# A change to a kernel

A Trainium2 kernel in raw Bass. Each change is traced through the code before it is run; then its result is given, and at the end why.

## The inputs

From the reference program:

~~~python
kernel_name = 'mk_cond_resid_d2_seqx_r4_64bf8c'
~~~

The reference program's inputs, by name, type and shape:

~~~text
x: float32 [16, 256, 512]
cond_2048: float32 [16, 512]
L0_cond_W_emb: float32 [512, 1024]
L0_cond_b_emb: float32 [1024]
L0_cond_g_norm: float32 [512]
L0_cond_W_qkv: float32 [512, 1536]
L0_cond_g_q: float32 [32]
L0_cond_g_k: float32 [32]
L0_cond_W_out: float32 [512, 512]
L1_cond_W_ih: float32 [512, 1536]
L1_cond_W_hh: float32 [512, 1536]
L1_cond_b_ih: float32 [1536]
L1_cond_b_hh: float32 [1536]
~~~

## The kernel

This version passes the check below. Parts that the changes do not touch are left out, as marked.

~~~python
from contextlib import ExitStack
import concourse.bass as bass
from concourse import mybir
F32 = mybir.dt.float32
F32R = mybir.dt.float32r
BF16 = mybir.dt.bfloat16
ALU = mybir.AluOpType
ACT = mybir.ActivationFunctionType
AXX = mybir.AxisListType.X
NB = 16
T = 256
D = 512
NH = 16
DH = 32
KC = 4
# ... lines 16 to 47 stand in the diff
def pieces(t):
    for k in range(START[t], START[t + 1]):
        tt, p = 2 + k // (3 * GP), k % (3 * GP)
        yield tt, p // GP, p % GP, p == 20 and tt + 1 < NT
def nth(b, i, g):
    return 4 * b + 2 * (1 - g) + i
def cond_resid_kernel(nc, x, cond, W_emb, b_emb, g_norm, W_qkv, g_q, g_k, W_out, W_ih, W_hh, b_ih, b_hh, out):
    gscr = nc.dram_tensor("gscr", [NT, 128, 4, 3, 128], F32, kind="Internal").ap()
    xscr = nc.dram_tensor("xscr", [T, NB, D], F32, kind="Internal").ap()
    with ExitStack() as ctx:
        arena = ctx.enter_context(nc.sbuf_tensor("arena", [128, SPACE // 4], F32))
        base = [ADDR]
        def sb(name, shape, dt=F32):
            n = 2 if dt == BF16 else 4
            for k in shape[1:]:
                n *= k
            h = nc.alloc_sbuf_tensor_at(name, shape, dt, offset=base[0])
            base[0] += (n + 31) // 32 * 32
            assert base[0] <= ADDR + SPACE, name
            return h[:]
        ident = sb("ident", [128, 128])
# ... lines 69 to 72 left out
        ssx = sb("ssx", [128, 2])
        msx = sb("msx", [128, 2])
        rx = sb("rx", [128, 2])
        ssq = sb("ssq", [128, 2, NH])
# ... lines 77 to 93 stand in the diff
        xf = sb("xf", [128, 2, T])
        xh = [sb(f"xh{e}", [128, KC, T], F32R) for e in range(2)]
        xl = [sb(f"xl{e}", [128, KC, T], F32R) for e in range(2)]
        a_xb = base[0]
        xb = sb("xb", [128, 2, D])
        raw = sb("raw", [128, 2, D])
        a_wo = base[0]
        wo_h = sb("wo_h", [128, KC, D], F32R)
        a_wl = base[0]
        wo_l = sb("wo_l", [128, KC, D], F32R)
        a_oh = base[0]
        oh = sb("oh", [128, KC, T], F32R)
        ol = sb("ol", [128, KC, T], F32R)
        xres = sb("xres", [128, D])
        x1s = sb("x1s", [128, D])
        xsq = sb("xsq", [128, D])
        a_V = base[0]
        V = sb("V", [128, 2, 2, D])
# ... lines 112 to 120 stand in the diff
        cnat = sb("cnat", [NB, D])
        vnat = sb("vnat", [14, 128])
        condT = sb("condT", [128, KC, 32])
        E2 = sb("E2", [128, 2, NB])
        E = sb("E", [128, NB])
        assert base[0] <= a_qk
        base[0] = a_oh
        bhh = sb("bhh", [128, 3 * D])
        base[0] = a_wl
        wout = sb("wout", [128, KC, D])
        base[0] = a_w
# ... lines 132 to 135 left out
        assert base[0] <= a_wi
        base[0] = a_qk
# ... lines 138 to 140 left out
        assert base[0] <= a_xb
        base[0] = a_wo
        nat1 = sb("nat1", [128, 3, D])
        assert base[0] <= a_wo + 16384
        nat = [nat0, nat1]
        GI = [GI0, GI1]
        base[0] = a_V
        outG = sb("outG", [128, 2, ST, 128])
        assert base[0] <= a_sq
        base[0] = a_P
        v_rz, v_v, v_w, v_n, v_c, v_h = (sb(f"v{k}", [128, 2, 128 if k == 0 else 64]) for k in range(6))
        base[0] = a_sq
        hG = sb("hG", [128, 2, 128])
        hT = sb("hT", [128, 128])
        x1n1 = sb("x1n1", [128, D])
# ... lines 156 to 165 stand in the diff
        whg = whh.rearrange("p c (g n) -> p c g n", g=3)
        def sem(name):
            return ctx.enter_context(nc.semaphore(name))
        s_x, s_xr, s_lcd, s_lc, s_lwe, s_lwo, s_bl = (
            sem(n) for n in ("x", "xres", "cond", "consts", "wemb", "wout", "biases"))
        s_lw = {g: sem(f"wqkv{g}") for g in range(3)}
        s_id, s_cT, s_cTs, s_vn, s_vT, s_cp, s_cd, s_ca, s_ss, s_aff, s_ws, s_wsd, s_woh, s_wi, s_bias = (
            sem(n) for n in ("ident", "cond_turned", "cond_kept", "consts_turned", "consts_kept", "cond_proj", "cond_low", "cond_high", "ss", "aff", "wq_high",
                             "wq_low", "wo_high", "wo_low", "bias_sum"))
        s_ssx, s_rx, s_xs, s_xT, s_xn, s_xh, s_xlo = (
            sem(n) for n in ("x_squares", "x_rsqrt", "x_scaled", "x_turned", "x_affine", "x_high", "x_low"))
        s_qkv, s_sq, s_red, s_rq, s_nrm, s_qT, s_v = (
            sem(n) for n in ("projected", "squared", "reduced", "rsqrt", "normed", "turned", "v_kept"))
        s_S, s_mx, s_ex, s_ri, s_rb, s_P, s_pa, s_pd, s_rT, s_pv, s_o, s_oh, s_ol, s_op = (
            sem(n) for n in ("scores", "maxima", "exps", "recips", "recips_wide", "p_turned", "p_low", "p_high", "recips_turned",
                             "pv", "o", "o_high", "o_low", "out_proj"))
        s_ev = {6: sem("bank6_empty"), 7: sem("bank7_empty")}
# ... lines 183 to 191 left out
        def emptied(eng, piece):
            eng.wait_ge(s_ev[BANK[piece]], EMPTIED[piece])
# ... lines 194 to 197 left out
        def _(sp):
            x_v = xscr.rearrange("(t s) b d -> t (s b) d", s=ST)
            x_j = xscr.rearrange("(t s) b (j f) -> t j b s f", s=ST, j=4)
            def load_x(b):
                if b:
                    sp.wait_ge(s_xT, 2 * b)
                sp.dma_start(xb, x[b].rearrange("(i p) d -> p i d", p=128)).then_inc(s_x, 16)
# ... lines 205 to 247 left out
            sp.dma_start(bias, b_ih.rearrange("(o n) -> o n", o=1).to_broadcast([128, 3 * D])).then_inc(s_bl, 16)
            sp.dma_start(bhh, b_hh.rearrange("(o n) -> o n", o=1).to_broadcast([128, 3 * D])).then_inc(s_bl, 16)
            for b in range(NB):
# ... lines 251 to 263 left out
                if b == NB - 1:
                    sp.wait_ge(s_qkv, 6 * NB)
                    sp.wait_ge(s_bz, 1)
                    for j in range(4):
                        sp.dma_start(BN[32 * j:32 * j + 32, :], b_hh[2 * D + 128 * j:2 * D + 128 * j + 128]
                                     .rearrange("(o n) -> o n", o=1).to_broadcast([32, 128])).then_inc(s_bb, 16)
# ... lines 270 to 326 left out
        def _(pe):
            def bank_free(piece):
                if EMPTIED[piece] > 1:
                    pe.wait_ge(s_ev[BANK[piece]], EMPTIED[piece] - 1)
                else:
                    pe.wait_ge(s_aff, 2)
            def x_transpose(b, half, bank):
                v = ps[:, bank, :].rearrange("p (c t) -> p c t", c=2)
                pe.wait_ge(s_xs, 2 * b + 2)
                for k in range(2):
                    for i in range(2):
                        c = 2 * half + k
                        last = pe.transpose(v[:, k, 128 * i:128 * i + 128], xb[:, i, 128 * c:128 * c + 128], ident)
                last.then_inc(s_xT, 1)
            def project(b, i, g, bank, between=None):
# ... lines 342 to 345 left out
                if b:
                    pe.wait_ge(s_xlo, 2 * b + 2)
                for c in range(KC):
                    if b == 0 and c < 3:
                        pe.wait_ge(s_xlo, 1 if c < 2 else 2)
                        pe.wait_ge(s_wsd, (3, 1 if c == 0 else 2, 4)[g])
                    if c == KC - 1 and between:
                        between()
                    for k, (xp, wp) in enumerate(((xh[e2], wqh), (xl[e2], wqh), (xh[e2], wql))):
                        last = pe.matmul(pB, xp[:, c, m], wp[:, c, n], start=(c == 0 and k == 0), stop=(c == KC - 1 and k == 2))
                last.then_inc(s_qkv, 1)
            def turn(b, i, g, bank):
                r = i
                v = ps[:, bank, :].rearrange("p (c t) -> p c t", c=KC)
                pe.wait_ge(s_nrm, nth(b, i, g) + 1)
# ... lines 361 to 419 stand in the diff
                last.then_inc(s_op, 1)
            def turn_x1(tt, bank):
                v = bank.rearrange("p (c t) -> p c t", c=KC)
                pe.wait_ge(s_xl[tt % 2], 16 * (tt // 2 + 1))
                if tt:
                    pe.wait_ge(s_1c, tt)
                for c in range(KC):
                    last = pe.transpose(v[:, c, :], x1n[tt % 2][:, 128 * c:128 * c + 128], ident)
                last.then_inc(s_1T, 1)
            pe.wait_ge(s_lcd, 16)
            pe.wait_ge(s_id, 2)
            for c in range(KC):
                last = pe.transpose(pM[:, NB * c:NB * c + NB], cnat[:, 128 * c:128 * c + 128], ident[0:NB, 0:NB])
            last.then_inc(s_cT, 1)
            pe.wait_ge(s_cTs, 1)
            pe.wait_ge(s_lwe, 16)
            for h in range(2):
                for c in range(KC):
                    last = pe.matmul(ps[32 * c:32 * c + 32, 4 + h, :], condT[:, c, :], wemb[:, c, D * h:D * h + D],
                                     start=True, stop=True)
                last.then_inc(s_cp, 1)
            pe.wait_ge(s_lc, 160)
            pe.transpose(pM[:, 128:142], vnat, ident[0:14, 0:14]).then_inc(s_vn, 1)
            pe.wait_ge(s_cTs, 3)
            for m in range(2 * KC):
                if m % KC == 0:
                    pe.wait_ge((s_cd, s_ca)[m // KC], 1)
                last = pe.matmul(pss[:, m, :], V[:, 1, m // KC, 128 * (m % KC):128 * (m % KC) + 128], E, start=True, stop=True)
            last.then_inc(s_ss, 1)
# ... lines 449 to 455 left out
            turn(0, 1, 1, 1)
            for half in range(2):
                bank_free(("rows", 1, half))
                x_transpose(1, half, BANK["rows", 1, half])
            def turn_first_q():
                pe.wait_ge(s_qk0[1], 1)
                turn(0, 0, 0, 0)
            project(0, 1, 2, 5, turn_first_q)
            def passed(piece, between=None):
                kind, *a = piece
                bank_free(piece)
                if kind == "project":
                    project(*a, BANK[piece], between and (lambda: passed(between)))
                elif kind == "turn":
                    turn(*a, BANK[piece])
# ... lines 471 to 508 stand in the diff
                    pe.matmul(ps[:, q, 0:192], ident, GI0[:, 0, 0:3, 64 * q:64 * q + 64], start=True, stop=False,
                              skip_group_check=True)
            def gate_piece(tt, g, k):
                G = 3 * tt + g
                half, c = k // KC, k % KC
                n = slice(256 * half, 256 * half + 256)
# ... lines 515 to 520 left out
                for j in range(4):
                    q = slice(32 * j, 32 * j + 32)
                    last = pe.matmul(F[G % 2][q, n], x1T[:, tt % 2, c, q], wih[:, c, g * D + 256 * half:g * D + 256 * half + 256],
                                     start=(c == 0), stop=(c == KC - 1), skip_group_check=True)
# ... lines 525 to 531 stand in the diff
                for g in range(3):
                    for k in range(GP):
                        gate_piece(tt, g, k)
                turn_x1(tt + 1, F[2])
            first_seed()
            for t in range(T):
                for q, c in ((0, 0), (0, 1), (1, 0), (0, 2), (0, 3), (1, 1), (1, 2), (1, 3)):
# ... lines 539 to 544 left out
                    elif (q, c) == (1, 0) and t:
# ... lines 546 to 548 left out
                    for j in range(4):
                        last = pe.matmul(ps[32 * j:32 * j + 32, q, 0:192], hT[:, 32 * c:32 * c + 32],
                                         whg[:, c, :, 128 * j + 64 * q:128 * j + 64 * q + 64],
                                         start=False, stop=(c == KC - 1), skip_group_check=True)
                    if c == KC - 1:
                        last.then_inc(s_sum[q], 1)
# ... lines 555 to 559 left out
        def _(v):
            def x_scale(b):
                v.wait_ge(s_rx, 2 * b + 2)
                for i in range(2):
                    v.tensor_scalar(xb[:, i, :], xb[:, i, :], rx[:, i:i + 1], None, ALU.mult).then_inc(s_xs, 1)
            def affine(b, half, bank):
                r = ps[:, bank, :].rearrange("p (c t) -> p c t", c=2)
                xo = xf1 if b < 2 and half else xf
                v.wait_ge(s_xT, 2 * b + half + 1)
                if b == 0 and half == 0:
                    v.wait_ge(s_aff, 5)
                if b:
                    v.wait_ge(s_xlo, 2 * b + half if b > 1 else half + 1)
                for k in range(2):
                    c = 2 * half + k
                    done = v.tensor_scalar(xo[:, k, :], r[:, k, :], Aff[:, c, b:b + 1], Shf[:, c, b:b + 1], ALU.mult, ALU.add)
                done.then_inc(*((s_ev[bank], 1) if b else (s_xn, 1)))
            def squares(b, i, g):
                k = nth(b, i, g)
                v.wait_ge(s_sq, k + 1)
                if k >= 2:
                    v.wait_ge(s_rq, 2 * (k - 1))
                v.tensor_reduce(ssq[:, i, :], sq[:, i, :].rearrange("p (h d) -> p h d", d=DH), AXX, ALU.add).then_inc(s_red, 1)
            def normalize(b, i, g):
                k = nth(b, i, g)
                rv = raw[:, i, :].rearrange("p (h d) -> p h d", d=DH)
                src = rv if k > 2 else ps[:, 2 + k, :].rearrange("p (h d) -> p h d", d=DH)
                if k == 2:
                    v.wait_ge(s_qT, 1)
                v.wait_ge(s_rq, 2 * k + 2)
                v.tensor_tensor(rv, src, rq[:, i, :].unsqueeze(2).to_broadcast([128, NH, DH]), ALU.mult).then_inc(s_nrm, 1)
            def keep_turned_k(i):
                v.wait_ge(s_qT, i + 1)
                v.tensor_copy(kT[0][:, i, :, :], ps[:, i, :].rearrange("p (c t) -> p c t", c=KC)).then_inc(s_qk0[1], 1)
            def wq_low(k, g, c0, c1):
                n = slice(g * D, (g + 1) * D)
# ... lines 596 to 621 stand in the diff
                if i:
                    v.wait_ge(s_xo[0], 16 * (b + 1))
                elif b:
                    v.wait_ge(s_xo[1], 16 * b)
                v.tensor_tensor(x1s, ps[:, BANK["out", b, i], :], xres, ALU.add).then_inc(s_ev[BANK["out", b, i]], 1)
            def keep_gate(tt, g, bank):
# ... lines 628 to 631 left out
                elif tt >= 2 and g == 0:
                    v.wait_ge(s_st[e2], 48 * (tt // 2))
                v.tensor_tensor(nat[e2][:, g, :], bank, bias[:, g * D:(g + 1) * D], ALU.add).then_inc(s_gb, 1)
# ... lines 635 to 637 left out
            v.tensor_tensor(E2, ident[:, 0:64].rearrange("p (a b) -> p a b", b=32)[:, :, 0:NB],
                            ident[:, 64:128].rearrange("p (a b) -> p a b", b=32)[:, :, 0:NB], ALU.add).then_inc(s_cTs, 1)
# ... lines 640 to 642 left out
            v.tensor_copy(V[:, 1, 0, :], ps[:, 4, :]).then_inc(s_cd, 1)
# ... lines 644 to 649 left out
            v.tensor_tensor(Aff, pss[:, 0:KC, :], vT[:, 0:KC].unsqueeze(2).to_broadcast([128, KC, NB]), ALU.add).then_inc(s_aff, 1)
            v.tensor_tensor(Shf, pss[:, KC:2 * KC, :], vT[:, KC:2 * KC].unsqueeze(2).to_broadcast([128, KC, NB]),
                            ALU.add).then_inc(s_aff, 1)
            v.tensor_scalar(gqs, vT[:, 12:13], float(DH) ** -0.5, None, ALU.mult).then_inc(s_aff, 1)
            v.wait_ge(s_aff, 3)
            v.tensor_tensor(gqs, gqs, vT[:, 13:14], ALU.mult).then_inc(s_aff, 1)
            v.wait_ge(s_aff, 1)
            v.scalar_tensor_tensor(out=Aff, in0=Aff, scalar=1.0, in1=vT[:, 8:12].unsqueeze(2).to_broadcast([128, KC, NB]),
                                   op0=ALU.add, op1=ALU.mult).then_inc(s_aff, 1)
            affine(0, 0, 0)
            affine(0, 1, 1)
            wq_low(0, 1, 1, KC)
            wq_low(1, 0, 0, KC)
            squares(0, 0, 1)
            wq_low(2, 2, 0, KC)
            squares(0, 1, 1)
            normalize(0, 0, 1)
            keep_turned_k(0)
            squares(0, 0, 0)
            normalize(0, 1, 1)
            x_scale(1)
            keep_turned_k(1)
# ... lines 672 to 738 stand in the diff
            for tt in range(2):
                for g in range(3):
                    keep_gate(tt, g, F[(3 * tt + g) % 2])
            for t in range(T):
                gi = GI[t // ST % 2][:, t % ST, 3, :]
                h_old, h_new = hG[:, (t + 1) % 2, :], hG[:, t % 2, :]
                f = [slice(0, 64), slice(64, 128)]
                def r_times_n(q):
                    v.wait_ge(s_tr, 2 * t + q + 1)
                    v.scalar_tensor_tensor(out=v_v[:, q, :], in0=v_rz[:, q, 0:64], scalar=1.0, in1=ps[:, q, 0:64],
                                           op0=ALU.add, op1=ALU.mult).then_inc(s_u, 1)
                def before_n(q):
                    v.wait_ge(s_u, 2 * t + q + 1)
                    v.scalar_tensor_tensor(out=v_w[:, q, :], in0=v_v[:, q, :], scalar=0.5, in1=gi[:, f[q]],
                                           op0=ALU.mult, op1=ALU.add).then_inc(s_w, 1)
# ... lines 754 to 756 left out
                def new_part(q):
                    v.wait_ge(s_n, 2 * t + q + 1)
                    v.tensor_tensor(v_n[:, q, :], v_n[:, q, :], v_c[:, q, :], ALU.mult).then_inc(s_d, 1)
                def new_h(q):
                    v.wait_ge(s_d, 2 * t + q + 1)
                    v.scalar_tensor_tensor(out=h_new[:, f[q]], in0=v_h[:, q, :], scalar=0.5, in1=v_n[:, q, :],
                                           op0=ALU.mult, op1=ALU.add).then_inc(s_h, 1)
# ... lines 764 to 780 left out
                turn_h(1)
                for pt, g, k, turned in pieces(t):
                    if k == GP - 1:
# ... lines 784 to 797 stand in the diff
                    emptied(s, ("rows", b, half))
                    if b > 1:
                        s.wait_ge(s_qkv, 6 * (b - 1))
                else:
                    s.wait_ge(s_xn, half + 1)
                s.copy(xh[b % 2][:, h, :], xf1 if b < 2 and half else xf).then_inc(s_xh, 1)
            def keep_raw(b, i, g):
                k = nth(b, i, g)
                bank = BANK["project", b, i, g]
                s.wait_ge(s_qkv, 6 * b + k - 4 * b + 1 if b else 6)
                s.wait_ge(s_qT, k - 1)
                s.copy(raw[:, i, :], ps[:, bank, :]).then_inc(s_ev[bank], 1)
            def square_raw(b, i, g):
                k = nth(b, i, g)
                emptied(s, ("project", b, i, g))
                s.wait_ge(s_red, k - 1)
                s.activation(sq[:, i, :], raw[:, i, :], ACT.Square).then_inc(s_sq, 1)
            def keep_turned(b, i, g):
                bank = BANK["turn", b, i, g]
# ... lines 817 to 823 stand in the diff
                    s.copy(kT[b % 2][:, i, :, :], r).then_inc(s_ev[bank], 1)
            def keep_v(b, i):
# ... lines 826 to 844 stand in the diff
                    s.wait_ge(s_g, 3 * (tt - 1))
                s.copy(x1T[:, tt % 2, :, :], bank.rearrange("p (c t) -> p c t", c=KC)).then_inc(s_1c, 1)
            def wq_high(g):
                n = slice(g * D, (g + 1) * D)
                s.wait_ge(s_lw[g], 16)
                s.copy(wqh[:, :, n], wstage[:, :, n]).then_inc(s_ws, 1)
            def square_first(k):
                s.wait_ge(s_qkv, k + 1)
# ... lines 853 to 859 stand in the diff
            x_high(0, 0)
# ... lines 861 to 867 stand in the diff
            s.copy(wo_h, wout).then_inc(s_woh, 1)
            square_first(2)
            keep_v(0, 0)
            x_high(1, 0)
            s.wait_ge(s_qT, 3)
            s.activation(qT[0][:, 0, :, :], ps[:, 0, :].rearrange("p (c t) -> p c t", c=KC), ACT.Copy,
                         scale=gqs).then_inc(s_qk0[0], 1)
            keep_v(0, 1)
            x_high(1, 1)
            exps(0, 0)
# ... lines 878 to 915 stand in the diff
            for t in range(T):
                def gates(q):
                    s.wait_ge(s_sum[q], t + 1)
                    s.activation(v_rz[:, q, :], ps[:, q, 64:192], ACT.Tanh, scale=0.5).then_inc(s_tr, 1)
                def one_less_z(q):
                    s.wait_ge(s_tr, 2 * t + q + 1)
                    s.activation(v_c[:, q, :], v_rz[:, q, 64:128], ACT.Copy, bias=0.5, scale=-0.5)
# ... lines 923 to 925 left out
                def seed(q):
                    if t == T - 1:
# ... lines 928 to 945 left out
        def _(g_):
            def rsqrt_x(b):
                g_.wait_ge(s_ssx, 2 * b + 2)
                g_.tensor_scalar(msx, ssx, 1.0 / D, EPS, ALU.mult, ALU.add).then_inc(s_rx, 1)
                g_.wait_ge(s_rx, 2 * b + 1)
                if b:
                    g_.wait_ge(s_xs, 2 * b)
                else:
                    g_.wait_ge(s_id, 4)
                g_.tensor_tensor(rx, msx, mh[:, 0:2], ALU.pow).then_inc(s_rx, 1)
            def x_low(b, half):
                h = slice(2 * half, 2 * half + 2)
                g_.wait_ge(s_xh, 2 * b + half + 1)
                g_.tensor_tensor(xl[b % 2][:, h, :], xf1 if b < 2 and half else xf, xh[b % 2][:, h, :].bitcast(F32), ALU.subtract).then_inc(s_xlo, 1)
            def rsqrt(b, i, g):
                k = nth(b, i, g)
                g_.wait_ge(s_red, k + 1)
                g_.tensor_scalar(msq[:, i, :], ssq[:, i, :], 1.0 / DH, EPS, ALU.mult, ALU.add).then_inc(s_rq, 1)
                g_.wait_ge(s_rq, 2 * k + 1)
                if k >= 2:
                    g_.wait_ge(s_nrm, k - 1)
                g_.tensor_tensor(rq[:, i, :], msq[:, i, :], mh, ALU.pow).then_inc(s_rq, 1)
            def clear(e2, k, n):
                g = GI[e2][:, k:k + n]
                g_.memset(g[:, :, 1:5, :], 0.0).then_inc(s_bz, 1)
                g_.tensor_copy(g[:, :, 0, :], BN.unsqueeze(1).to_broadcast([128, n, 128])).then_inc(s_bz, 1)
            g_.memset(ident, 0.0).then_inc(s_id, 1)
            g_.wait_ge(s_id, 1)
            g_.affine_select(out=ident, in_=ident, compare_op=ALU.not_equal, fill=1.0, base=0, pattern=[[-1, 128]],
                             channel_multiplier=1).then_inc(s_id, 1)
            g_.memset(condT, 0.0).then_inc(s_id, 1)
            g_.memset(mh, -0.5).then_inc(s_id, 1)
# ... lines 978 to 980 left out
            g_.wait_ge(s_lwo, 16)
            for c in range(KC):
                w = wout[:, c, 128 * c:128 * c + 128]
                g_.tensor_tensor(w, w, ident, ALU.add).then_inc(s_wi, 1)
            rsqrt_x(1)
            rsqrt(0, 0, 1)
            rsqrt(0, 1, 1)
            rsqrt(0, 0, 0)
            x_low(1, 0)
            x_low(1, 1)
            rsqrt(0, 1, 0)
            g_.wait_ge(s_woh, 1)
            for c in range(KC):
                g_.tensor_tensor(wo_l[:, c, :], wout[:, c, :], wo_h[:, c, :].bitcast(F32), ALU.subtract).then_inc(s_wi, 1)
            for b in range(NB - 1):
# ... lines 996 to 1004 stand in the diff
                    x_low(m, 1)
            g_.wait_ge(s_red, 4 * NB)
            g_.memset(hG, 0.0).then_inc(s_bz, 1)
            g_.wait_ge(s_qkv, 6 * NB)
# ... lines 1009 to 1015 stand in the diff
                tt, k = t // ST, t % ST
                g_.wait_ge(s_h, 2 * t + 2)
                if k == 0:
                    loaded(g_, tt)
                    if tt >= 2:
                        g_.wait_ge(s_out[tt % 2], 64 * (tt // 2))
                g_.tensor_tensor(outG[:, tt % 2, k, :], hG[:, t % 2, :], GI[tt % 2][:, k, 4, :],
# ... lines 1023 to 1044 left out
~~~

## The check

Each version is built for the chip and then run in the instruction-level simulator with its race detector on. The run must end, and the outputs must be finite and agree with the reference within bounds. A version can fail by a data race, a semaphore race, a deadlock, NaN or inf, wrong values, a read of memory that it has not written, or a refusal by the build. The simulator fills memory that was never written with NaN and refuses most reads of bytes that still belong to an earlier tile.

## Change 1, to the kernel above

~~~diff
--- before.py
+++ after.py
@@ -16,32 +16,31 @@
 ST = 8
 NT = T // ST
 NU = NB * 8
+NP = NU // 2
 EPS = 1e-6
 ADDR = 16512
 SPACE = 212832
 PASS = [("rows", 1, 0), ("rows", 1, 1), ("project", 0, 1, 0)]
-for _U in range(8 * NB):
-    _b, _u = _U // 8, _U % 8
-    _n, _m = _b + 1, _b + 2
-    PASS += [("recips", _U)]
-    if _n < NB:
-        PASS += {0: [("project", _n, 0, 1)], 1: [("project", _n, 1, 1)], 3: [("project", _n, 0, 0), ("turn", _n, 0, 1)],
-                 4: [("project", _n, 1, 0), ("turn", _n, 1, 1)], 5: [("project", _n, 0, 2)],
-                 6: [("project", _n, 1, 2), ("turn", _n, 0, 0)], 7: [("out", _b, 0)]}.get(_u, [])
-    elif _u == 5:
-        PASS += [("out", _b, 0)]
-    if _u == (0 if _b else 1):
-        PASS += [("turn", _b, 1, 0)]
-    if _b and _u == 2:
-        PASS += [("out", _b - 1, 1)]
-    if _m < NB and _u in (5, 6):
-        PASS += [("rows", _m, _u - 5)]
+def slots(p):
+    b, v = p // 4, p % 4
+    n, m = b + 1, b + 2
+    if n == NB:
+        return [(None, None, None), ((None, ("out", b - 1, 1), ("out", b, 0), None)[v], None, None)]
+    rows = ("rows", m, v - 2) if m < NB and v > 1 else None
+    return [
+        [(("project", n, 0, 1), None, None), (("project", n, 1, 1), None if b else ("turn", 0, 1, 0), None)],
+        [(("project", n, 0, 0), ("turn", n, 0, 1), None), (("out", b - 1, 1) if b else None, ("turn", n, 1, 1), None)],
+        [(("project", n, 1, 0), ("turn", n, 0, 0), None), (("project", n, 0, 2), None, rows)],
+        [(("project", n, 1, 2), None, rows), (("out", b, 0), ("turn", n, 1, 0), None)],
+    ][v]
+for _p in range(NP):
+    PASS += [("recips", _p)] + [_x for _slot in slots(_p) for _x in _slot if _x]
 BANK = {p: 6 if p[0] in ("project", "out") or p == ("rows", 1, 1) else 7 for p in PASS}
 EMPTIED = {}
 for _p in PASS:
     EMPTIED[_p] = sum(BANK[_p] == BANK[_o] for _o in EMPTIED) + 1
 BANK["out", NB - 1, 1] = 7
-EMPTIED["out", NB - 1, 1] = EMPTIED["recips", 8 * NB - 1] + 1
+EMPTIED["out", NB - 1, 1] = EMPTIED["recips", NP - 1] + 1
 GP = 2 * KC
 PIECES = 3 * GP * (NT - 2)
 START = [min(3 * _t, PIECES) for _t in range(T + 1)]
@@ -77,17 +76,18 @@
         msq = sb("msq", [128, 2, NH])
         rq = sb("rq", [128, 2, NH])
         mh = sb("mh", [128, NH])
-        nmx = sb("nmx", [128, 2, 4])
-        rsum = sb("rsum", [128, 2, 4])
-        rinv = sb("rinv", [128, 2, 4])
-        rB = sb("rB", [128, 128])
-        rTs = sb("rTs", [128, 2, 128])
+        nmx = sb("nmx", [128, 2, 4, 2])
+        rsum = sb("rsum", [128, 2, 2, 4])
+        rinv = sb("rinv", [128, 8])
+        rB = sb("rB", [128, 2, 128])
+        rTs = sb("rTs", [128, 2, 256])
         bias = sb("bias", [128, 3 * D])
         a_w = base[0]
         wqh = sb("wqh", [128, KC, 3 * D], F32R)
         wql = sb("wql", [128, KC, 3 * D], F32R)
         a_wi = base[0]
-        base[0] += 4 * KC * 3 * D
+        P = sb("P", [128, 4, 4, T])
+        base[0] = a_wi + 4 * KC * 3 * D
         wih = sb("wih", [128, KC, 3 * D])
         a_qk = base[0]
         qT, kT = ([sb(f"{n}T{e}", [128, 2, KC, 128]) for e in range(2)] for n in "qk")
@@ -112,9 +112,8 @@
         a_sq = base[0]
         sq = sb("sq", [128, 2, D])
         a_P = base[0]
-        P = sb("P", [128, 2, 4, T])
-        PT = sb("PT", [128, 4, 2, 128])
-        xf1 = PT[:, 2:4, :, :].rearrange("p j k t -> p j (k t)")
+        PT = sb("PT", [128, 2, 4, 2, 128])
+        xf1 = sb("xf1", [128, 2, T])
         base[0] = a_wi
         wemb = sb("wemb", [128, KC, 2 * D])
         wstage = sb("wstage", [128, KC, 3 * D])
@@ -156,10 +155,9 @@
         x1n = [x1n0, x1n1]
         assert base[0] <= a_P
         ps = ctx.enter_context(nc.psum_tensor("ps", [128, 8, 512], F32))
-        pS = [ps[:, k, 0:T] for k in range(4)]
-        pS2 = [ps[:, 0:2, 0:T], ps[:, 2:4, 0:T]]
+        pS = [ps[:, 0:4, T * e:T * e + T] for e in range(2)]
         pP = ps[:, 4:6, :].rearrange("p a (j k t) -> p (a j) k t", j=2, k=2)
-        pO, pR = ps[:, 5, 0:128], ps[:, 7, 0:128]
+        pO, pR = ps[:, 5, 0:256], ps[:, 7, 0:256]
         pM = ps[:, 7, :]
         F = [ps[:, 6, :], ps[:, 2, :], ps[:, 3, :]]
         pss = ps[:, 6, 0:2 * KC * NB].rearrange("p (m b) -> p m b", b=NB)
@@ -361,59 +359,71 @@
                 for c in range(KC):
                     last = pe.transpose(v[:, c, :], raw[:, r, 128 * c:128 * c + 128], ident)
                 last.then_inc(s_qT, 1)
-            def scores(U):
-                b, c, i = U // 8, U % 4, U % 8 // 4
-                if U == 0:
+            def scores(p):
+                b, i, c = p // 4, p % 4 // 2, 2 * (p % 2)
+                if p == 0:
                     pe.wait_ge(s_qk0[1], 2)
                     pe.wait_ge(s_qk0[0], 1)
                     pe.wait_ge(s_v, 1)
-                elif U % 8 == 0:
+                elif p % 4 == 0:
                     emptied(pe, ("turn", b, 1, 1))
                     emptied(pe, ("turn", b, 0, 0))
-                elif U % 8 == 4:
+                elif p % 4 == 2:
                     emptied(pe, ("turn", b, 1, 0))
-                if U:
-                    pe.wait_ge(s_ex, 2 * U)
-                for j in range(4):
-                    q = slice(32 * j, 32 * j + 32)
-                    last = pe.matmul(pS[j], qT[b % 2][q, i, c, :], kT[b % 2][q, :, c, :], start=True, stop=True)
+                if p:
+                    pe.wait_ge(s_ex, 2 * p)
+                for e in range(2):
+                    for j in range(4):
+                        q = slice(32 * j, 32 * j + 32)
+                        last = pe.matmul(pS[e][:, j, :], qT[b % 2][q, i, c + e, :], kT[b % 2][q, :, c + e, :],
+                                         start=True, stop=True)
                 last.then_inc(s_S, 1)
             def turn_p(U):
-                if U == NU - 1:
-                    pe.wait_ge(s_ex, 2 * NU)
+                p, e = U // 2, U % 2
+                if U == NU - 2:
+                    pe.wait_ge(s_ex, NU)
                 elif U == 0:
                     pe.wait_ge(s_v, 2)
                 for j in range(4):
-                    if j == 2 and U:
-                        pe.wait_ge(s_o, U)
+                    if e and j == 0:
+                        pe.wait_ge(s_pa, U)
+                    elif e and j == 2:
+                        pe.wait_ge(s_pd, U)
+                    elif p and j == 2:
+                        pe.wait_ge(s_o, p)
                     for k in range(2):
-                        last = pe.transpose(pP[:, j, k, :], P[:, U % 2, j, 128 * k:128 * k + 128], ident)
+                        last = pe.transpose(pP[:, j, k, :], P[:, U % 4, j, 128 * k:128 * k + 128], ident)
                     if j % 2:
                         last.then_inc(s_P, 1)
-            def times_v(U):
-                b, c = U // 8, U % 4
-                pe.wait_ge(s_pa, U + 1)
-                pe.wait_ge(s_pd, U + 1)
-                if U % 8 == 0 and b:
+            def times_v(p):
+                b, c = p // 4, 2 * (p % 2)
+                pe.wait_ge(s_pa, 2 * p + 2)
+                pe.wait_ge(s_pd, 2 * p + 2)
+                if p % 4 == 0 and b:
                     emptied(pe, ("project", b, 0, 2))
                     emptied(pe, ("project", b, 1, 2))
-                for k in range(2):
-                    for j in range(4):
-                        h = 4 * c + j
-                        last = pe.matmul(pO[32 * j:32 * j + 32, :], V[:, b % 2, k, 32 * h:32 * h + 32], PT[:, j, k, :],
-                                         start=(k == 0), stop=(k == 1))
+                for e in range(2):
+                    for k in range(2):
+                        for j in range(4):
+                            h = 4 * (c + e) + j
+                            last = pe.matmul(pO[32 * j:32 * j + 32, 128 * e:128 * e + 128], V[:, b % 2, k, 32 * h:32 * h + 32],
+                                             PT[:, e, j, k, :], start=(k == 0), stop=(k == 1))
                 last.then_inc(s_pv, 1)
-            def turn_recips(U):
-                bank_free(("recips", U))
-                pe.wait_ge(s_rb, U + 1)
-                pe.transpose(pR, rB, ident).then_inc(s_rT, 1)
-            def out_proj(b, i):
+            def turn_recips(p):
+                bank_free(("recips", p))
+                pe.wait_ge(s_rb, p + 1)
+                for e in range(2):
+                    last = pe.transpose(pR[:, 128 * e:128 * e + 128], rB[:, e, :], ident)
+                last.then_inc(s_rT, 1)
+            def out_proj(b, i, between=None):
                 bank = BANK["out", b, i]
                 m = slice(128 * i, 128 * i + 128)
-                pe.wait_ge(s_ol, 8 * b + 4 * i + 4)
+                pe.wait_ge(s_ol, 4 * b + 2 * i + 2)
                 if (b, i) == (0, 0):
                     pe.wait_ge(s_wi, 2 * KC)
                 for c in range(KC):
+                    if c == KC - 1 and between:
+                        between()
                     for k, (op, wp) in enumerate(((oh, wo_h), (ol, wo_h), (oh, wo_l))):
                         last = pe.matmul(ps[:, bank, :], op[:, c, m], wp[:, c, :], start=(c == 0 and k == 0),
                                          stop=(c == KC - 1 and k == 2))
@@ -471,38 +481,24 @@
                 elif kind == "rows":
                     x_transpose(*a, BANK[piece])
                 else:
-                    out_proj(*a)
+                    out_proj(*a, between and (lambda: passed(between)))
             scores(0)
             passed(("project", 0, 1, 0))
-            for U in range(NU):
-                b, u = U // 8, U % 8
-                n, m = b + 1, b + 2
-                if U + 1 < NU:
-                    scores(U + 1)
-                turn_p(U)
-                turn_recips(U)
-                if u == 2 and b:
-                    passed(("out", b - 1, 1))
-                elif u == 5 and n == NB or u == 7 and n < NB:
-                    passed(("out", b, 0))
-                if n < NB:
-                    if u == 0:
-                        passed(("project", n, 0, 1), ("turn", b, 1, 0) if b else None)
-                    elif u == 1:
-                        passed(("project", n, 1, 1), None if b else ("turn", 0, 1, 0))
-                    elif u == 3:
-                        passed(("project", n, 0, 0), ("turn", n, 0, 1))
-                    elif u == 4:
-                        passed(("project", n, 1, 0), ("turn", n, 1, 1))
-                    elif u == 5:
-                        passed(("project", n, 0, 2))
-                    elif u == 6:
-                        passed(("project", n, 1, 2), ("turn", n, 0, 0))
-                    if u in (5, 6) and m < NB:
-                        passed(("rows", m, u - 5))
-                elif u == 0:
-                    passed(("turn", b, 1, 0))
-                times_v(U)
+            for p in range(NP):
+                if p + 1 < NP:
+                    scores(p + 1)
+                turn_p(2 * p)
+                turn_recips(p)
+                for e, (piece, within, behind) in enumerate(slots(p)):
+                    if e:
+                        turn_p(2 * p + 1)
+                    if piece:
+                        passed(piece, within)
+                    elif within:
+                        passed(within)
+                    if behind:
+                        passed(behind)
+                times_v(p)
             def first_seed():
                 loaded(pe, 0)
                 for q in range(2):
@@ -525,7 +521,7 @@
                 if k == GP - 1:
                     last.then_inc(s_g, 1)
             emptied(pe, ("out", NB - 1, 0))
-            emptied(pe, ("recips", NU - 1))
+            emptied(pe, ("recips", NP - 1))
             turn_x1(0, F[2])
             passed(("out", NB - 1, 1))
             for tt in range(2):
@@ -596,26 +592,33 @@
                 v.wait_ge(s_ws, k + 1)
                 v.tensor_tensor(wql[:, c0:c1, n], wstage[:, c0:c1, n], wqh[:, c0:c1, n].bitcast(F32),
                                 ALU.subtract).then_inc(s_wsd, 1)
-            def maxima(U, h):
-                v.wait_ge(s_S, U + 1)
-                v.tensor_reduce(nmx[:, U % 2, 2 * h:2 * h + 2], pS2[h], AXX, ALU.max, negate=True).then_inc(s_mx, 1)
-            def scale(U):
-                emptied(v, ("recips", U))
-                v.wait_ge(s_pv, U + 1)
-                v.tensor_tensor(rTs[:, U % 2, :], pO, rTs[:, U % 2, :], ALU.mult).then_inc(s_o, 1)
-            def high(U):
-                b, c, i = U // 8, U % 4, U % 8 // 4
-                v.wait_ge(s_o, U + 1)
-                if U == 0:
+            def maxima(p, h):
+                j = slice(2 * h, 2 * h + 2)
+                v.wait_ge(s_S, p + 1)
+                v.tensor_reduce(nmx[:, p % 2, j, :], ps[:, j, :].rearrange("p j (e t) -> p j e t", e=2), AXX, ALU.max,
+                                negate=True).then_inc(s_mx, 1)
+            def keep_turned_p(U):
+                v.wait_ge(s_P, 2 * U + 2)
+                v.tensor_copy(PT[:, U % 2, 2:4, :, :], pP[:, 2:4, :, :]).then_inc(s_pd, 1)
+            def scale(p):
+                emptied(v, ("recips", p))
+                v.wait_ge(s_pv, p + 1)
+                v.tensor_tensor(rTs[:, p % 2, :], pO, rTs[:, p % 2, :], ALU.mult).then_inc(s_o, 1)
+            def high(p):
+                b, i, c = p // 4, p % 4 // 2, 2 * (p % 2)
+                v.wait_ge(s_o, p + 1)
+                if p == 0:
                     v.wait_ge(s_bias, 1)
                 if b and c == 0:
                     v.wait_ge(s_op, 2 * (b - 1) + i + 1)
-                v.tensor_copy(oh[:, c, 128 * i:128 * i + 128], rTs[:, U % 2, :]).then_inc(s_oh, 1)
-            def low(U):
-                c, i = U % 4, U % 8 // 4
+                v.tensor_copy(oh[:, c:c + 2, 128 * i:128 * i + 128],
+                              rTs[:, p % 2, :].rearrange("p (c t) -> p c t", c=2)).then_inc(s_oh, 1)
+            def low(p):
+                i, c = p % 4 // 2, 2 * (p % 2)
                 q = slice(128 * i, 128 * i + 128)
-                v.wait_ge(s_oh, U + 1)
-                v.tensor_tensor(ol[:, c, q], rTs[:, U % 2, :], oh[:, c, q].bitcast(F32), ALU.subtract).then_inc(s_ol, 1)
+                v.wait_ge(s_oh, p + 1)
+                v.tensor_tensor(ol[:, c:c + 2, q], rTs[:, p % 2, :].rearrange("p (c t) -> p c t", c=2),
+                                oh[:, c:c + 2, q].bitcast(F32), ALU.subtract).then_inc(s_ol, 1)
             def out_sum(b, i):
                 v.wait_ge(s_op, 2 * b + i + 1)
                 v.wait_ge(s_xr, 16 * (2 * b + i + 1))
@@ -672,67 +675,71 @@
             affine(1, 0, BANK["rows", 1, 0])
             normalize(0, 0, 0)
             affine(1, 1, BANK["rows", 1, 1])
-            def recips(U):
-                v.wait_ge(s_ex, 2 * U + 2)
-                v.reciprocal(rinv[:, U % 2, :], rsum[:, U % 2, :]).then_inc(s_ri, 1)
-                if U:
-                    v.wait_ge(s_rT, U)
-                v.wait_ge(s_ri, U + 1)
-                v.tensor_copy(rB.rearrange("p (j d) -> p j d", j=4),
-                              rinv[:, U % 2, :].unsqueeze(2).to_broadcast([128, 4, DH])).then_inc(s_rb, 1)
+            def recips(p):
+                v.wait_ge(s_ex, 2 * p + 2)
+                v.reciprocal(rinv.rearrange("p (e j) -> p e j", e=2), rsum[:, p % 2, :, :]).then_inc(s_ri, 1)
+                if p:
+                    v.wait_ge(s_rT, p)
+                v.wait_ge(s_ri, p + 1)
+                v.tensor_copy(rB.rearrange("p e (j d) -> p (e j) d", j=4),
+                              rinv.unsqueeze(2).to_broadcast([128, 8, DH])).then_inc(s_rb, 1)
             maxima(0, 0)
             maxima(0, 1)
             recips(0)
-            for U in range(NU):
-                b, u = U // 8, U % 8
+            for p in range(NP):
+                b, w = p // 4, p % 4
                 n, m = b + 1, b + 2
-                if U:
-                    scale(U - 1)
-                if U + 1 < NU:
-                    maxima(U + 1, 0)
-                    maxima(U + 1, 1)
-                v.wait_ge(s_P, 2 * U + 2)
-                if U == 0:
-                    v.wait_ge(s_xlo, 4)
-                v.tensor_copy(PT[:, 2:4, :, :], pP[:, 2:4, :, :]).then_inc(s_pd, 1)
-                if U:
-                    high(U - 1)
-                    low(U - 1)
-                if U == 0:
+                if p:
+                    scale(p - 1)
+                if w == 1 and n < NB:
+                    squares(n, 1, 1)
+                if p + 1 < NP:
+                    maxima(p + 1, 0)
+                keep_turned_p(2 * p)
+                if p == 0:
                     squares(0, 1, 0)
-                elif U == 1:
+                if n < NB:
+                    if w == 1:
+                        normalize(n, 0, 1)
+                    elif w == 2:
+                        normalize(n, 0, 0)
+                    elif w == 3:
+                        normalize(n, 1, 0)
+                if p + 1 < NP:
+                    maxima(p + 1, 1)
+                if w == 1 and n < NB:
+                    normalize(n, 1, 1)
+                if p:
+                    high(p - 1)
+                    low(p - 1)
+                if w == 2 and m < NB:
+                    x_scale(m)
+                keep_turned_p(2 * p + 1)
+                if p == 0:
                     normalize(0, 1, 0)
                 if n < NB:
-                    if u == 1:
+                    if w == 0:
                         squares(n, 0, 1)
-                    elif u == 2:
-                        squares(n, 1, 1)
-                        normalize(n, 0, 1)
-                    elif u == 3:
-                        normalize(n, 1, 1)
-                    elif u == 4:
+                    elif w == 1:
                         squares(n, 0, 0)
-                        if m < NB:
-                            x_scale(m)
-                    elif u == 5:
+                    elif w == 2:
                         squares(n, 1, 0)
-                        normalize(n, 0, 0)
-                    elif u == 6:
-                        normalize(n, 1, 0)
-                if U + 1 < NU:
-                    recips(U + 1)
-                if U == 0:
+                if w == 3 and m < NB:
+                    affine(m, 1, BANK["rows", m, 1])
+                if p + 1 < NP:
+                    recips(p + 1)
+                if p == 0:
                     v.wait_ge(s_bl, 32)
                     v.tensor_tensor(bias[:, 0:2 * D], bias[:, 0:2 * D], bhh[:, 0:2 * D], ALU.add).then_inc(s_bias, 1)
-                if b and u == 2:
+                if b and w == 1:
                     out_sum(b - 1, 1)
-                elif u == 5 and n == NB or u == 7 and n < NB:
+                elif w == 2 and n == NB or w == 3 and n < NB:
                     out_sum(b, 0)
-                if m < NB and u in (5, 6):
-                    affine(m, u - 5, BANK["rows", m, u - 5])
-            scale(NU - 1)
-            high(NU - 1)
-            low(NU - 1)
+                if w == 2 and m < NB:
+                    affine(m, 0, BANK["rows", m, 0])
+            scale(NP - 1)
+            high(NP - 1)
+            low(NP - 1)
             v.wait_ge(s_b0, 64)
             v.transpose(hT, hG[:, 1, :]).then_inc(s_hc, 1)
             out_sum(NB - 1, 1)
@@ -784,14 +791,13 @@
                         keep_gate(pt, g, F[(3 * pt + g) % 2])
         @block.scalar
         def _(s):
-            def square(b):
+            def square(b, i):
                 s.wait_ge(s_x, 16 * (b + 1))
-                if b:
+                if b and i == 0:
                     s.wait_ge(s_rx, 2 * b)
-                for i in range(2):
-                    if b or i:
-                        s.wait_ge(s_ssx, 2 * b + i)
-                    s.activation(xsq, xb[:, i, :], ACT.Square, accum_out=ssx[:, i:i + 1]).then_inc(s_ssx, 1)
+                if b or i:
+                    s.wait_ge(s_ssx, 2 * b + i)
+                s.activation(xsq, xb[:, i, :], ACT.Square, accum_out=ssx[:, i:i + 1]).then_inc(s_ssx, 1)
             def x_high(b, half):
                 h = slice(2 * half, 2 * half + 2)
                 if b:
@@ -817,7 +823,7 @@
                 r = ps[:, bank, :].rearrange("p (c t) -> p c t", c=KC)
                 s.wait_ge(s_qT, nth(b, i, g) + 1)
                 if b >= 2 and i == 0:
-                    s.wait_ge(s_S, 8 * (b - 1))
+                    s.wait_ge(s_S, 4 * (b - 1))
                 if g == 0:
                     s.activation(qT[b % 2][:, i, :, :], r, ACT.Copy, scale=gqs).then_inc(s_ev[bank], 1)
                 else:
@@ -826,19 +832,25 @@
                 bank = BANK["project", b, i, 2] if b else (2, 5)[i]
                 s.wait_ge(s_qkv, 6 * b + 5 + i if b else 4 + i)
                 if b >= 2 and i == 0:
-                    s.wait_ge(s_pv, 8 * (b - 1))
+                    s.wait_ge(s_pv, 4 * (b - 1))
                 s.copy(V[:, b % 2, i, :], ps[:, bank, :]).then_inc(s_ev[bank] if b else s_v, 1)
-            def exps(U, h):
-                s.wait_ge(s_mx, 2 * U + h + 1)
-                for j in (2 * h, 2 * h + 1):
-                    last = s.activation(P[:, U % 2, j, :], pS[j], ACT.Exp, bias=nmx[:, U % 2, j:j + 1],
-                                        accum_out=rsum[:, U % 2, j:j + 1])
+            def exps(p, h):
+                s.wait_ge(s_mx, 2 * p + h + 1)
+                for e in range(2):
+                    for j in (2 * h, 2 * h + 1):
+                        last = s.activation(P[:, (2 * p + e) % 4, j, :], pS[e][:, j, :], ACT.Exp,
+                                            bias=nmx[:, p % 2, j, e:e + 1], accum_out=rsum[:, p % 2, e, j:j + 1])
                 last.then_inc(s_ex, 1)
-            def keep_recips(U):
-                s.wait_ge(s_rT, U + 1)
+            def keep_recips(p):
+                s.wait_ge(s_rT, p + 1)
+                if p >= 2:
+                    s.wait_ge(s_ol, p - 1)
+                s.copy(rTs[:, p % 2, :], pR).then_inc(s_ev[7], 1)
+            def keep_turned_p(U):
+                s.wait_ge(s_P, 2 * U + 1)
                 if U >= 2:
-                    s.wait_ge(s_ol, U - 1)
-                s.copy(rTs[:, U % 2, :], pR).then_inc(s_ev[7], 1)
+                    s.wait_ge(s_pv, U // 2)
+                s.copy(PT[:, U % 2, 0:2, :, :], pP[:, 0:2, :, :]).then_inc(s_pa, 1)
             def x1_keep(tt, bank):
                 s.wait_ge(s_1T, tt + 1)
                 if tt >= 2:
@@ -853,7 +865,8 @@
                 if k == 2:
                     s.wait_ge(s_red, 1)
                 s.activation(sq[:, k % 2, :], ps[:, 2 + k, :], ACT.Square).then_inc(s_sq, 1)
-            square(0)
+            square(0, 0)
+            square(0, 1)
             s.wait_ge(s_cp, 2)
             s.copy(V[:, 1, 1, :], ps[:, 5, :]).then_inc(s_ca, 1)
             wq_high(1)
@@ -861,7 +874,8 @@
             x_high(0, 1)
             wq_high(0)
             wq_high(2)
-            square(1)
+            square(1, 0)
+            square(1, 1)
             square_first(0)
             square_first(1)
             s.wait_ge(s_wi, KC)
@@ -878,38 +892,48 @@
             exps(0, 1)
             keep_raw(0, 1, 0)
             square_raw(0, 1, 0)
-            for U in range(NU):
-                b, u = U // 8, U % 8
+            for p in range(NP):
+                b, w = p // 4, p % 4
                 n, m = b + 1, b + 2
-                if u == 6 and m < NB:
+                if w == 3 and m < NB:
                     x_high(m, 0)
-                s.wait_ge(s_P, 2 * U + 1)
-                if U:
-                    s.wait_ge(s_pv, U)
-                s.copy(PT[:, 0:2, :, :], pP[:, 0:2, :, :]).then_inc(s_pa, 1)
-                if U + 1 < NU:
-                    exps(U + 1, 0)
-                keep_recips(U)
-                if U + 1 < NU:
-                    exps(U + 1, 1)
-                if u == (0 if b else 1):
-                    keep_turned(b, 1, 0)
+                keep_turned_p(2 * p)
+                keep_recips(p)
+                if p + 1 < NP:
+                    exps(p + 1, 0)
                 if n < NB:
-                    if u in (0, 1):
-                        keep_raw(n, u, 1)
-                        square_raw(n, u, 1)
-                    elif u == 2 and m < NB:
-                        square(m)
-                    elif u in (3, 4):
-                        keep_turned(n, u - 3, 1)
-                        keep_raw(n, u - 3, 0)
-                        square_raw(n, u - 3, 0)
-                    elif u == 5:
+                    if w == 0:
+                        keep_raw(n, 0, 1)
+                        square_raw(n, 0, 1)
+                    elif w == 1:
+                        keep_turned(n, 0, 1)
+                        keep_raw(n, 0, 0)
+                        square_raw(n, 0, 0)
+                    elif w == 2:
+                        keep_turned(n, 0, 0)
+                        keep_raw(n, 1, 0)
+                        square_raw(n, 1, 0)
+                    else:
+                        keep_v(n, 1)
+                keep_turned_p(2 * p + 1)
+                if p + 1 < NP:
+                    exps(p + 1, 1)
+                if n < NB:
+                    if w == 0:
+                        if b == 0:
+                            keep_turned(0, 1, 0)
+                        keep_raw(n, 1, 1)
+                        square_raw(n, 1, 1)
+                    elif w == 1:
+                        keep_turned(n, 1, 1)
+                    elif w == 2:
                         keep_v(n, 0)
-                    elif u == 6:
-                        keep_turned(n, 0, 0)
-                        keep_v(n, 1)
-                    if u == 7 and m < NB:
+                    else:
+                        keep_turned(n, 1, 0)
+                if m < NB:
+                    if w < 2:
+                        square(m, w)
+                    elif w == 3:
                         x_high(m, 1)
             for tt in range(3):
                 x1_keep(tt, F[2])
@@ -996,9 +1020,9 @@
                 n, m = b + 1, b + 2
                 rsqrt(n, 0, 1)
                 rsqrt(n, 1, 1)
+                rsqrt(n, 0, 0)
                 if m < NB:
                     rsqrt_x(m)
-                rsqrt(n, 0, 0)
                 rsqrt(n, 1, 0)
                 if m < NB:
                     x_low(m, 0)
@@ -1009,7 +1033,7 @@
             g_.wait_ge(s_bb, 64)
             for k in range(4):
                 clear(0, 2 * k, 2)
-            g_.wait_ge(s_S, NU)
+            g_.wait_ge(s_S, NP)
             for k in range(4):
                 clear(1, 2 * k, 2)
             for t in range(T):
~~~

### Trace

1. Inventory, in diff order.
- Schedule: `NP = 64`, `slots(p)` fills `PASS`, `BANK`, `EMPTIED`; units become pairs.
- SBUF: `nmx`, `rsum`, `rB`, `rTs` resized, `rinv` reshaped; `P` moves to `a_wi` with 4 slots; `PT` gets 2 slots; `xf1` becomes its own buffer.
- PSUM: `pS` uses both halves of banks 0-3; `pO` and `pR` are 256 wide.
- PE: `scores`, `turn_p`, `times_v`, `turn_recips`, `out_proj(between)`, main loop.
- DVE: `maxima`, `keep_turned_p`, `scale`, `high`, `low`, `recips`, loop.
- ACT: `square(b, i)`, wait constants, `exps`, `keep_recips`, `keep_turned_p`, loop.
- Pool: `rsqrt(n,0,0)` ahead of `rsqrt_x(m)`; `s_S` wait `NP`.

2. Space. `nmx` 32→64 B, `rsum` 32→64, `rinv` stays 32, `rB` 512→1024, `rTs` 1024→2048: +1600. The tail was P 8192 + PT 4096 = 12288 and is now 8192 + 2048 = 10240: −2048. Net −448 B, so the limit holds.

3. Does `P` at `a_wi` meet live data? It takes 4·4·256·4 = 16384 B, exactly the bytes of `wemb`; `wstage` starts at +16384 and `wih` at +24576. The last `wemb` read precedes `s_cp` 2, and ACT runs `s.wait_ge(s_cp, 2)` long before `exps(0, 0)`. Clean. The `v_*` buffers now lie over `PT` slot 0. `v_rz` is written after `s_sum`, hence after all of `times_v`, and DVE has waited for `s_pv` 64 in `scale(NP - 1)`.

4. PSUM in `scores`: row tile j writes only bank j, both halves, so different row tiles never share a bank. The second `start=True` clears bits, not the finished half's data. In `times_v`, quadrant j of bank 5 finishes its e=0 group (k=0,1) before e=1 starts. No partial sum is lost.

5. `turn_p` at p=0. U=0 waits `s_v` 2. U=1 waits `s_pa` 1 before bank 4 and `s_pd` 1 before bank 5. At p=5, U=10 takes bank 4 after `times_v(4)` waited `s_pa` 10, and bank 5 after `s_o` 5, the read of `pO`. For `P`, `scores(p+1)` waited `s_ex` 2(p+1); at p=63 there is no next score, and `U == NU - 2` = 126 waits `s_ex` 128. Every read follows its exps.

6. Slot reuse. `exps(p+1)` writes slots (2p+2)%4 and (2p+3)%4, last read by `turn_p(2p-2)` and `turn_p(2p-1)`; its `s_mx` wait follows `s_S` p+2, issued after them on PE. `PT`: ACT waits `s_pv` U//2 = p, and DVE's `scale(p - 1)` waited `s_pv` p. Both copies are protected. `rTs`: `keep_recips` waits `s_ol` p−1, which is `low(p-2)`. `rsum` is read by `recips(p-1)`, ahead on DVE of `maxima(p+1,0)`.

7. `rinv` lost its double buffer. Can `reciprocal(p)` overwrite it while the copy of p−1 still reads? Between them DVE waits `s_P` in `keep_turned_p(2p-1)`; PE issued that turn after `turn_recips(p-1)` had waited `s_rb` p. The copy has completed by then. The read-after-write is closed by `s_ri`.

8. Shapes. `maxima` reduces [128,2,2,256] to [128,2,2]. `rB` as "p (e j) d" merges strides 128 and 32 over 8. `rinv` matches e,j order, and transposing gives row 32j+d, column 128e+t, the layout of `pO`. `high` writes [128,2,128] from a matching view. All legal for DVE; the scale has one PSUM input.

9. Bank counts. PASS and PE take the same order from `slots`. At p=0 bank 7: recips, turn(0,1,0). At p=4b+3 bank 7: recips, rows(m,1), turn(n,1,0), emptied by ACT, DVE, ACT; each PE write waits for the previous count, so increments cannot swap. Bank 6 there: project(n,1,2), out(b,0). In the last batch turn(15,1,0) has already passed at p=59, and out(14,1), out(15,0) fall at p=61, 62; DVE sums them at w=1 and w=2.

10. Deadlock, w=0: `keep_raw(n,0,1)` frees bank 6 before ACT needs turn 2p+1. At p=0, turn(0,1,0) needs `s_nrm` 4; DVE's `normalize(0,1,0)` follows only `keep_turned_p(1)`, which PE issued before that slot. ACT's `keep_raw(1,1,1)` needs `s_qT` 4, from the turn inside the project. It resolves.

11. w=1: turn(n,0,1) needs `normalize(n,0,1)`, which comes before DVE waits for turn 2p+1; turn(n,1,1) needs `normalize(n,1,1)`, also before it. out(b−1,1) needs `s_ol` 4b, given by `low(4b-1)` in w=0. No cycle. w=2: `x_scale(m)` waits `s_rx` 2m+2; Pool gets there through `rsqrt(n,0,0)`, whose squares ran in w=1, and both `square(m, i)` calls lie in w=0 and w=1.

12. w=3: `affine(m,0)` ended w=2, so ACT's first `x_high(m, 0)` proceeds. `affine(m,1)` waits `s_xlo` 2m+1; Pool needs only that `x_high` and `rsqrt(n,1,0)`. PE issued rows(m,1) in slot 0. turn(n,1,0) then finds bank 7 free, and ACT has done `exps` before its `keep_turned`. `high(4b+2)` waits `s_op` 2b, which is out(b−1,1) from w=1. Out(b,0) needs `s_ol` 4b+2, from `low(4b+1)` in w=2.

13. `square(m, 0)` now waits `s_x` for batch m at the end of w=0, earlier than old u=2. `load_x(m)` needs `s_xT` 2m, reached one batch before. Could its SP place stand behind a store that needs `out_sum(b-1,1)` at w=1? The SP loop body is left out, so this cannot be settled; no printed line shows such an order.

14. Other constants: `s_S` 4(b−1) and `s_pv` 4(b−1) cover all four pairs of batch b−2; Pool's `s_S` 64 covers the last scores. `xf1` no longer shares `PT`, so the dropped `s_xlo` 4 wait has nothing to guard. `high(0)` waits `s_bias` 1, set at the end of p=0.

15. Weighing: no fault in the printed lines. The riskiest new access is exps' write to `P` over `wemb`, closed by `s.wait_ge(s_cp, 2)`; the remaining doubt is the earlier `square(m, 0)` against unseen SP order, which would appear as a hang. The forecast is a pass.

Verdict before the run: it passes the check (chance of passing: 77 in 100).

### Result

The version passed the check. It also gave the right result on a Trainium2 chip.

## Why change 1 passed

A near version failed with a data race:

~~~text
PsumBankConflict: PSUM bank conflict (core 0): Activation READ(ps) and the earlier DVE READ(ps) both use PSUM bank 0, partitions 0-31, and nothing orders them: the earlier instruction is DVE instruction #36 and engine Activation is only synchronized with DVE instructions through #35.
Prior Instruction I-20009 : DVE TensorReduce wait:S[scores]>=1 out=[dt.float32@nmx_61_set+4:[[16, 128], [1, 4]]] in=[dt.float32@ps_set+256:[[4096, 128], [512, 4], [1, 256]]] op=AluOpType.max axis=AxisListType.X negate=True  update:S[maxima]++1
[cut]
~~~

From that version to this one (the hunks that bear on the fault; 2 others are left out):

~~~diff
--- before.py
+++ after.py
@@ -593,7 +593,9 @@
                 v.tensor_tensor(wql[:, c0:c1, n], wstage[:, c0:c1, n], wqh[:, c0:c1, n].bitcast(F32),
                                 ALU.subtract).then_inc(s_wsd, 1)
-            def maxima(U):
-                v.wait_ge(s_S, U // 2 + 1)
-                v.tensor_reduce(nmx[:, U % 4, :], pS[U % 2], AXX, ALU.max, negate=True).then_inc(s_mx, 1)
+            def maxima(p, h):
+                j = slice(2 * h, 2 * h + 2)
+                v.wait_ge(s_S, p + 1)
+                v.tensor_reduce(nmx[:, p % 2, j, :], ps[:, j, :].rearrange("p j (e t) -> p j e t", e=2), AXX, ALU.max,
+                                negate=True).then_inc(s_mx, 1)
             def keep_turned_p(U):
                 v.wait_ge(s_P, 2 * U + 2)
@@ -682,6 +684,6 @@
                 v.tensor_copy(rB.rearrange("p e (j d) -> p (e j) d", j=4),
                               rinv.unsqueeze(2).to_broadcast([128, 8, DH])).then_inc(s_rb, 1)
-            maxima(0)
-            maxima(1)
+            maxima(0, 0)
+            maxima(0, 1)
             recips(0)
             for p in range(NP):
@@ -693,5 +695,5 @@
                     squares(n, 1, 1)
                 if p + 1 < NP:
-                    maxima(2 * p + 2)
+                    maxima(p + 1, 0)
                 keep_turned_p(2 * p)
                 if p == 0:
@@ -705,5 +707,5 @@
                         normalize(n, 1, 0)
                 if p + 1 < NP:
-                    maxima(2 * p + 3)
+                    maxima(p + 1, 1)
                 if w == 1 and n < NB:
                     normalize(n, 1, 1)
@@ -833,9 +835,10 @@
                     s.wait_ge(s_pv, 4 * (b - 1))
                 s.copy(V[:, b % 2, i, :], ps[:, bank, :]).then_inc(s_ev[bank] if b else s_v, 1)
-            def exps(U):
-                s.wait_ge(s_mx, U + 1)
-                for j in range(4):
-                    last = s.activation(P[:, U % 4, j, :], pS[U % 2][:, j, :], ACT.Exp, bias=nmx[:, U % 4, j:j + 1],
-                                        accum_out=rsum[:, U % 4, j:j + 1])
+            def exps(p, h):
+                s.wait_ge(s_mx, 2 * p + h + 1)
+                for e in range(2):
+                    for j in (2 * h, 2 * h + 1):
+                        last = s.activation(P[:, (2 * p + e) % 4, j, :], pS[e][:, j, :], ACT.Exp,
+                                            bias=nmx[:, p % 2, j, e:e + 1], accum_out=rsum[:, p % 2, e, j:j + 1])
                 last.then_inc(s_ex, 1)
             def keep_recips(p):
@@ -886,6 +889,6 @@
             keep_v(0, 1)
             x_high(1, 1)
-            exps(0)
-            exps(1)
+            exps(0, 0)
+            exps(0, 1)
             keep_raw(0, 1, 0)
             square_raw(0, 1, 0)
@@ -898,5 +901,5 @@
                 keep_recips(p)
                 if p + 1 < NP:
-                    exps(2 * p + 2)
+                    exps(p + 1, 0)
                 if n < NB:
                     if w == 0:
@@ -915,5 +918,5 @@
                 keep_turned_p(2 * p + 1)
                 if p + 1 < NP:
-                    exps(2 * p + 3)
+                    exps(p + 1, 1)
                 if n < NB:
                     if w == 0:
~~~

`scores` packs the pair's two units into the two halves of banks 0-3. The easiest break is DVE taking maxima of one part while ACT takes exps of another in the same bank. The PSUM page forbids even read against read by two engines in one bank and quadrant, and the message reports exactly such a pair.

Here `maxima(p, h)` reads `ps[:, j, :]` with `j = slice(2 * h, 2 * h + 2)`, both halves of two whole banks. `exps(p, h)` waits `s.wait_ge(s_mx, 2 * p + h + 1)` and reads those same banks. While `exps(p, 0)` is in banks 0 and 1, `maxima(p, 1)` is in banks 2 and 3. The next pair's maxima need `scores(p + 1)`, which waits `s_ex` 2(p+1).

The near version split by unit: `pS[U % 2]` is one half of all four banks. The message names DVE #36, input offset 256, `[512, 4]`, output `nmx` +4, `scores` >= 1: that is `maxima(1)`. The Activation side is likely `exps(0)`, whose `s.wait_ge(s_mx, U + 1)` reaches only #35, likely `maxima(0)`. Both read bank 0, at different columns.

The trace in hindsight. The forecast was right. But the deciding hazard was never tested: step 4 checks PE row tiles in banks 0-3, step 8 only the shape of `maxima`, and no step asks whether ACT and DVE meet in those banks. Step 15 ranks `P` over `wemb` as the riskiest access, while the near version failed on the bank split. Steps 5 to 7 and 9 to 12 do close the slot, count and deadlock risks; their numbers recount. Step 13 rested on left-out SP lines; the pass settles that `square(m, 0)` does not hang.

To carry over. When a change packs two units' scores into halves of the same PSUM banks, check that the DVE and ACT hand-over is split by whole bank, not by column half, or that a wait orders the two engines' accesses, because two engines' reads of one bank and quadrant also collide when nothing orders them.
